# A change to a kernel

A Trainium2 kernel in raw Bass. Each change is traced through the code before it is run; then its result is given, and at the end why.

## The inputs

From the reference program:

~~~python
kernel_name = 'mk_adaln_ffn_d1_seqx_r2_5ca7ce'
_drawn_inputs = setup_inputs
def setup_inputs(seed: int=0):
    np.random.seed(seed)
    _w = jnp.asarray
    def _rec_inputs():
        import jax
        import jax.numpy as jnp
        _rk = jax.random.key(seed)
        x = -7.109e-05 + 0.9999 * jax.random.normal(jax.random.fold_in(_rk, 1), (32, 128, 2048), jnp.float32)
        _lenS = 128 - jax.random.randint(jax.random.fold_in(_rk, 7), (32,), 0, max(1, 128 // 4) + 1, jnp.int32)
        _lenS2 = 128 - jax.random.randint(jax.random.fold_in(_rk, 8), (32,), 0, max(1, 128 // 4) + 1, jnp.int32)
        itok_B_0_30 = jax.random.randint(jax.random.fold_in(_rk, 11), (32,), 0, 31, jnp.int32)
        return (x, itok_B_0_30)
    x, itok_B_0_30 = _rec_inputs()
    def _L0_cond_setup():
        import jax, jax.numpy as jnp
        import numpy as np
        B, C, D, T, S = (64, 128, 128, 2048, 32)
        key = jax.random.key(seed)
        k1, k2, k3 = jax.random.split(key, 3)
        x = jax.random.normal(k1, (B, C, T), dtype=jnp.float32)
        subjects = jax.random.randint(k2, (B,), 0, S, dtype=jnp.int64)
        weights = jax.random.normal(k3, (S, C, D), dtype=jnp.float32) * (1.0 / np.sqrt(C))
        return {'x': x, 'subjects': subjects, 'weights': weights}
    _L0_cond_all = _L0_cond_setup()
    _L0_cond_in = {k: v for k, v in _L0_cond_all.items() if k in ('weights',)}
    del _L0_cond_all
    def _L0_ffn_setup():
        import jax, jax.numpy as jnp
        import numpy as np
        BATCH, TOK, DIM, OUT = (4, 1024, 2048, 2048)
        E, R, TOP_K = (8, 16, 2)
        SCALING = 16.0 / R
        key = jax.random.key(seed)
        ks = jax.random.split(key, 6)
        return {'x': jax.random.normal(ks[0], (BATCH, TOK, DIM), dtype=jnp.float32), 'W_base': jax.random.normal(ks[1], (OUT, DIM), dtype=jnp.float32) / np.sqrt(DIM), 'b_base': jax.random.normal(ks[2], (OUT,), dtype=jnp.float32) * 0.01, 'W_gate': jax.random.normal(ks[3], (E, DIM), dtype=jnp.float32) * 0.01, 'A': jax.random.normal(ks[4], (E, R, DIM), dtype=jnp.float32) / np.sqrt(DIM), 'B': jax.random.normal(ks[5], (OUT, OUT // OUT * R * 0 + R), dtype=jnp.float32)[None].repeat(E, 0) * 0.0 + jax.random.normal(ks[5], (E, OUT, R), dtype=jnp.float32) * 0.02}
    _L0_ffn_all = _L0_ffn_setup()
    _L0_ffn_in = {k: v for k, v in _L0_ffn_all.items() if k in ('W_base', 'b_base', 'W_gate', 'A', 'B')}
    del _L0_ffn_all
    return {'x': x, 'itok_B_0_30': itok_B_0_30, 'L0_cond_weights': _L0_cond_in['weights'], 'L0_ffn_W_base': _L0_ffn_in['W_base'], 'L0_ffn_b_base': _L0_ffn_in['b_base'], 'L0_ffn_W_gate': _L0_ffn_in['W_gate'], 'L0_ffn_A': _L0_ffn_in['A'], 'L0_ffn_B': _L0_ffn_in['B']}
def setup_inputs(seed=0):
    import zlib
    import numpy as np
    out = dict(_drawn_inputs(seed))
    spreads = {}
    factors = {'L0_ffn_b_base': 8.0}
    for name, (base, spread) in spreads.items():
        noise = np.random.default_rng([zlib.crc32(name.encode()), seed]).standard_normal(out[name].shape)
        drawn = base * np.exp(spread * noise) if base else spread * noise
        out[name] = jnp.asarray(drawn.astype(out[name].dtype))
    for name, factor in factors.items():
        out[name] = (out[name] * factor).astype(out[name].dtype)
    return out
~~~

## The kernel

This version passes the check below. Parts that the changes do not touch are left out, as marked.

~~~python
from contextlib import ExitStack
import concourse.bass as bass
from concourse import mybir
P = 128
NB = 32
T = 2048
O = 2048
NP = NB // 2
KH = T // 2
C4 = 4
Q = C4 * P
NSTEP = 2 * NP
E, R = 8, 16
ER = E * R
HW = ER + E
NU = 8
# ... lines 17 to 32 left out
AX_X = mybir.AxisListType.X
NPROD = 7
A11, S1, A12, S2, A22, S4, S3 = range(NPROD)
B11, T1, B21, T2, T4, B22, T3 = range(NPROD)
# ... lines 37 to 40 left out
def adaln_ffn_kernel(nc, x, idx, w_cond, w_base, b_base, w_gate, a_lora, b_lora, out):
    part_dram = nc.dram_tensor("part_scratch", [NB, P, O], F32, kind="Internal").ap()
    h_dram = nc.dram_tensor("h_scratch", [NP, P, 2 * HW], F32, kind="Internal").ap()
    ft_dram = nc.dram_tensor("ft_scratch", [P, 3 * 2 * C4 * HW], F16, kind="Internal").ap()
    bt_dram = nc.dram_tensor("bt_scratch", [P, 2 * O], F16, kind="Internal").ap()
    wt_dram = nc.dram_tensor("wt_scratch", [NPROD, 2, P, 2, C4, Q], F16, kind="Internal").ap()
    inv_dram = nc.dram_tensor("inv_scratch", [P, O], BF16, kind="Internal").ap()
    with ExitStack() as ctx:
# ... lines 49 to 52 left out
        def sem(name):
            return ctx.enter_context(nc.semaphore(name))
        TT = sb("TT", [P, NPROD, 2, 2, C4, Q], F16)
        FT = sb("FT", [P, 3, 2, C4 * HW], F16)
        BT = sb("BT", [P, 2, O], F16)
        bias = BT[:, :, :].rearrange("p s o -> p (s o)").bitcast(F32)
        inv_w = sb("inv_w", [P, O], BF16)
        X = sb("x", [P, 2, KH])
        XP = sb("x_parts", [P, 2, 2, KH], F16)
# ... lines 62 to 69 left out
        late_words = sb("late_words", [P, 1472])
# ... lines 71 to 111 left out
        rest = sb("rest", [P, 2, E])
        rest_max = sb("rest_max", [P, 2, 1])
        pick2 = sb("pick2", [P, 2, E])
        top_p = sb("top_p", [P, 2, E])
        top_sum = sb("top_sum", [P, 2, 1])
        rtop = sb("rtop", [P, 2, 1])
        route = sb("route", [P, 2, E])
        hw_max = sb("hw_max", [P, 2, 1])
        hw_clamped = sb("hw_clamped", [P, 2, 1])
        hw_pow2 = sb("hw_pow2", [P, 2, 1])
        hw_rpow2 = sb("hw_rpow2", [P, 2, 1])
        hw_inv = sb("hw_inv", [P, 2])
        BX = [bank("bank_x0"), bank("bank_x1")]
        BY = [bank("bank_y0"), bank("bank_y1")]
        BZ = bank("bank_z")
        BD = bank("bank_d")
        BC = bank("bank_c")
        BH = bank("bank_h")
        def bank_of(g, i):
            if g == NU // 2:
                return (BX[1], BD)[i % 2]
            if g > NU // 2:
                return (BX[1], BD, BZ, BY[0])[i]
            return (BX[0], BX[1], BY[0], BY[1])[i]
        xr_rows = XR[:, :, :].rearrange("p (s t) n -> p s (t n)", t=2)
        xp_rows = XP[:, :, :, :].rearrange("p a b n -> p (a b n)").bitcast(F32).rearrange("p (s n) -> p s n", s=2)
        af_rows = AF[:, :, :].rearrange("p (s t) n -> p s (t n)", t=2)
        early_rows = [xr_rows[:, 1, :], xr_rows[:, 2, :], bias[:, 0:KH], bias[:, KH:2 * KH]]
# ... lines 140 to 146 stand in the diff
        def t_full(g, q):
            if g >= NU // 2:
                return {T1: slot_rows[:, 8, :], T3: late_words[:, 784:1296], T2: XR[:, 4, :], T4: XR[:, 5, :]}[q]
            return {T1: PC[:, 1, :], T3: PC[:, 2, :], T2: TM[:, 0, :], T4: TM[:, 1, :]}[q]
        WINDOWS = []
        for g in range(NU):
            WINDOWS += [(g, (0, 1, 2, 3))] if g == WHOLE else [(g, (0, 1)), (g, (2, 3))]
        SAVED = (B11, B22, B21, T1, T3, T2, T4)
        full = [AF[:, 2 * i:2 * i + 2, :].rearrange("p a n -> p (a n)") for i in range(2)]
        def window_of(n):
            return WINDOWS[n - 1] if 0 < n <= len(WINDOWS) else (None, ())
        def window_ahead(n):
            return WINDOWS[n] if n < len(WINDOWS) else (None, ())
        def halves(row, chunks):
            return row.rearrange("p (a n) -> p a n", a=2)[:, :, chunks[0] * P:(chunks[-1] + 1) * P]
        def n_window(g, c):
            return 1 + [i for i, (unit, chunks) in enumerate(WINDOWS) if unit == g and c in chunks][0]
        late = [TT[:, q, 1, :, :, :].rearrange("p s c n -> p (s c n)") for q in range(NPROD)]
        a_staged = late[0].bitcast(F32)
        g_staged = late[2].bitcast(F32)[0:E]
        b_staged = late[4].bitcast(F32)
        b_columns = late[5].bitcast(F32)
        b_transposed = late[3].bitcast(F32)
        junk = late[1]
        F_WORDS = 2 * C4 * HW
        F12 = [late[q].bitcast(F32)[:, 0:F_WORDS].rearrange("p (c n) -> p c n", n=HW) for q in (T1, T3)]
        F21 = [late[q].bitcast(F32)[:, F_WORDS:F_WORDS + C4 * HW].rearrange("p (c n) -> p c n", n=HW)
               for q in (T1, T3)]
        BT_first = late[4]
        FT_second = XP[:, :, :, :].rearrange("p a b n -> p (a b n)")[:, 0:3 * 2 * C4 * HW].rearrange(
            "p (f s n) -> p f s n", f=3, s=2)
# ... lines 178 to 184 stand in the diff
        bias_in = sem("bias_in")
        ft_out = sem("ft_out")
        bt_out = sem("bt_out")
        ft_in = sem("ft_in")
        bt_in = sem("bt_in")
        xr_in = [sem(f"xr{i}_in") for i in range(NXR)]
        xr_out = [sem(f"xr{i}_out") for i in range(NXR)]
        bg_rows = [sem(f"bg_rows{i}_in") for i in range(2)]
        bg_sums = sem("bg_sums")
        bg_scaled = sem("bg_scaled")
        bg_rows_scaled = sem("bg_rows_scaled")
        bg_diag = sem("bg_diag")
        bg_spread = sem("bg_spread")
        bg_inv = sem("bg_inv")
        bg_inv_out = sem("bg_inv_out")
        bg_tr = sem("bg_tr")
        bg_copied = sem("bg_copied")
        bg_sum_first = sem("bg_sum_first")
        bg_sum = sem("bg_sum")
        bg_hi = sem("bg_hi")
        bg_lo = sem("bg_lo")
        bg_out = [sem(f"bg_out{i}") for i in range(NPIECE)]
        t_in = [[sem(f"t{i}_{q}_in") for q in range(NPROD)] for i in range(2)]
        inv_in = [sem(f"inv{i}_in") for i in range(2)]
        h_out = sem("h_out")
        h_in = sem("h_in")
        consts = sem("consts")
        pool_chain = sem("pool_chain")
# ... lines 213 to 247 left out
        w_tr = sem("w_tr")
        w_first = sem("w_first")
        w_lo = sem("w_lo")
        w_sum = sem("w_sum")
        w_sum_hi = sem("w_sum_hi")
        w_sum_lo = sem("w_sum_lo")
# ... lines 254 to 263 left out
        f_lo = sem("f_lo")
# ... lines 265 to 274 left out
        NJ = O // P
# ... lines 276 to 295 left out
            return C4 * g + c + 1
        def piece(g, c, part):
            return (2 * (C4 * g + c) + part) % NPIECE
        def piece_turn(g, c, part):
            return 16 * ((2 * (C4 * g + c) + part) // NPIECE + 1)
        def xr_slot(m):
            return m % NXR
        def xr_turn(m):
            return 16 * (m // NXR + 1)
        def tile_of(j):
            s, c = j // 4, j % 4
            return c // 2, s * KH + (c % 2) * Q
        H0_PIECE = piece(NU - 1, C4 - 2, 1)
        assert H0_PIECE == 1
        block = ctx.enter_context(nc.Block())
        @block.sync
        def _(sp):
            def load_x(n):
                p, k = pair(n)
                sp.dma_start(X[:, :, :], x[2 * p:2 * p + 2, :, k * KH:(k + 1) * KH].rearrange("b p t -> p b t")
                             ).then_inc(x_in, 16)
                for i in range(2):
                    b = 2 * p + i
                    row = sp.value_load(idx_sb[0:1, b:b + 1], min_val=0, max_val=w_cond.shape[0] - 1)
                    sp.dma_start(WC[:, i, :], w_cond[bass.ds(row, 1)].rearrange("a c d -> c (a d)")
                                 ).then_inc(wc_in, 16)
            def load_rows(g):
                k, u = g // NU, g % NU
# ... lines 324 to 330 stand in the diff
                for i in range(2):
                    o = s * KH + i * Q + r * P
                    if chunks[0] == 0:
                        sp.dma_start(xp_rows[:, i, :], w_base[o:o + P, KH:T]).then_inc(bg_rows[i], 16)
                    else:
                        sp.dma_start(halves(xp_rows[:, i, :], chunks), halves(w_base[o:o + P, KH:T], chunks)
                                     ).then_inc(bg_rows[i], 16)
            def store_piece(g, c, part):
                s, r = g // 4, g % 4
                sp.wait_ge((bg_hi, bg_lo)[part], n_chunk(g, c))
                at = piece(g, c, part)
                sp.dma_start(wt_dram[:, s, :, part, c, r * P:(r + 1) * P].rearrange("q p n -> p q n"), pieces[:, at, :, :]
                             ).then_inc(bg_out[at], 16)
            def store_inv(g):
                s, r = g // 4, g % 4
                sp.wait_ge(bg_inv, g + 1)
                sp.dma_start(inv_dram[:, s * KH:(s + 1) * KH].rearrange("p (i n) -> p i n", i=2)[:, :, r * P:(r + 1) * P],
                             inv_piece.rearrange("p (i n) -> p i n", i=2)).then_inc(bg_inv_out, 16)
            def load_inv(s):
                sp.dma_start(inv_w[:, s * KH:(s + 1) * KH], inv_dram[:, s * KH:(s + 1) * KH]).then_inc(inv_in[s], 16)
            def load_tile(m):
                n, j = m // 8, m % 8
                p, k = pair(n)
                i, o = tile_of(j)
                src = x if k == 0 else part_dram
                sp.dma_start(XR[:, xr_slot(m), :], src[2 * p + i, :, o:o + Q]).then_inc(xr_in[xr_slot(m)], 16)
            def store_tile(m):
                n, j = m // 8, m % 8
                p, k = pair(n)
                i, o = tile_of(j)
                if k == 1 and j < 4:
                    sp.wait_ge(d_added, 8 * (n - NP) + j + 1)
                elif m < 8 * NSTEP - 1:
                    sp.wait_ge(r_added, m + 1)
                else:
                    sp.wait_ge(last_added, 1)
                dst = part_dram if k == 0 else out
                sp.dma_start(dst[2 * p + i, :, o:o + Q], XR[:, xr_slot(m), :]).then_inc(xr_out[xr_slot(m)], 16)
            sp.dma_start(idx_sb[:, :], idx.rearrange("(a b) -> a b", a=1)).then_inc(idx_in, 16)
            load_rows(0)
            sp.wait_ge(idx_in, 16)
            load_x(0)
            load_rows(1)
            sp.dma_start(a_staged, a_rows).then_inc(a_in, 16)
            sp.dma_start(g_staged, w_gate).then_inc(g_in, 16)
            sp.dma_start(b_staged.rearrange("p (e n) -> p e n", e=E), b_rows).then_inc(b_in, 16)
            for g in range(2, NU // 2):
                sp.wait_ge(w_tr, 4 * (g - 1))
                load_rows(g)
            sp.wait_ge(xp_lo, 2)
            load_rows(4)
# ... lines 382 to 403 stand in the diff
            load_tile(4)
            load_tile(5)
            sp.wait_ge(h_ready, 1)
            sp.dma_start(h_dram[0], h[:, :, :].rearrange("p b n -> p (b n)")).then_inc(h_out, 16)
            for m in range(3):
                sp.wait_ge(xr_out[xr_slot(m)], xr_turn(m))
                load_tile(m + NXR)
            sp.wait_ge(xp_lo, 4)
            load_x(2)
            for n in range(NSTEP):
                p, k = pair(n)
                g, chunks = window_of(n)
                if chunks:
                    if chunks[0] == 0:
                        store_inv(g)
                    store_piece(g, chunks[0], 0)
                    store_piece(g, chunks[0], 1)
                    store_piece(g, chunks[1], 0)
                    if len(chunks) > 2:
                        store_piece(g, chunks[1], 1)
                for j in range(4 if n == 0 else 0, 8):
                    m = 8 * n + j
                    store_tile(m)
                    if len(chunks) == 2 and j == 0:
                        store_piece(g, chunks[1], 1)
                    if n == NP - 1 and j == 0:
                        sp.wait_ge(bg_out[H0_PIECE], piece_turn(NU - 1, C4 - 2, 1))
                        sp.wait_ge(h_out, 16)
                        sp.dma_start(h0[:, :, :].rearrange("p b n -> p (b n)"), h_dram[0]).then_inc(h_in, 16)
                        sp.wait_ge(h_done, NP)
                        sp.wait_ge(ft_out, 16)
                        sp.dma_start(FT[:, :, :, :].rearrange("p f s n -> p (f s n)"), ft_dram).then_inc(ft_in, 16)
# ... lines 436 to 459 left out
                    if n == NP - 1 and j == 3:
                        sp.wait_ge(bg_inv_out, 16 * NU)
# ... lines 462 to 470 left out
        def _(pool):
# ... lines 472 to 483 left out
            def w_lower(g):
                u = g % NU
                for i, q in enumerate((T1, T3, T2, T4)):
                    if g >= NU // 2:
                        pool.wait_ge(w_sum_hi, 4 * g - NU + i + 1)
                    elif q in (T1, T3):
                        pool.wait_ge(w_sum_hi, 2 * g + i + 1)
                    else:
                        pool.wait_ge(w_sum, 4 * g + i + 1)
                        link(nc.gpsimd.tensor_copy(t_dst(q, u, 0), quads(t_full(g, q))))
                    nc.gpsimd.tensor_tensor(t_dst(q, u, 1), quads(t_full(g, q)), t_dst(q, u, 0),
                                            ALU.subtract).then_inc(w_sum_lo, 1)
            def add_bias(m):
                _, o = tile_of(m % 8)
                pool.wait_ge(xr_in[xr_slot(m)], xr_turn(m))
                link(nc.gpsimd.tensor_tensor(XR[:, xr_slot(m), :], XR[:, xr_slot(m), :], bias[:, o:o + Q], ALU.add))
# ... lines 500 to 506 left out
            def split_f_lo(k, dst):
                pool.wait_ge(f_hi, k + 1)
                nc.gpsimd.tensor_tensor(dst[:, 0:2, 1, :].rearrange("p f (c n) -> p f c n", n=HW),
                                        F12[k].rearrange("p (f c) n -> p f c n", f=2),
                                        dst[:, 0:2, 0, :].rearrange("p f (c n) -> p f c n", n=HW), ALU.subtract)
                nc.gpsimd.tensor_tensor(dst[:, 2, 1, :].rearrange("p (c n) -> p c n", n=HW), F21[k],
                                        dst[:, 2, 0, :].rearrange("p (c n) -> p c n", n=HW),
                                        ALU.subtract).then_inc(f_lo, 1)
            def add_r(m):
                n, j = m // 8, m % 8
                if n >= NP:
                    if j >= 4:
                        pool.wait_ge(d_added, 8 * (n - NP) + j + 1)
                    else:
                        pool.wait_ge(xr_in[xr_slot(m)], xr_turn(m))
                pool.wait_ge(r_ready, m + 1)
                nc.gpsimd.tensor_tensor(XR[:, xr_slot(m), :], XR[:, xr_slot(m), :], TM[:, m % 2, :],
                                        ALU.add).then_inc(r_added, 1)
            pool.wait_ge(b_in, 16)
            for k in range(4):
                part = nc.gpsimd.tensor_copy(
                    b_columns[:, k * Q:(k + 1) * Q].rearrange("p (j e r) -> p e j r", j=NJ // 4, e=E),
                    b_staged.rearrange("p (e j r) -> p e j r", e=E, j=NJ)[:, :, k * (NJ // 4):(k + 1) * (NJ // 4), :])
            part.then_inc(b_reordered, 1)
            for g in range(4):
                w_lower(g)
            pool.wait_ge(a_copied, 4)
            pool.wait_ge(f_full, 2)
            for k in range(2):
                ins = nc.gpsimd.tensor_tensor(F21[k], F12[k][:, C4:2 * C4, :], F12[k][:, 0:C4, :], ALU.subtract)
# ... lines 537 to 552 stand in the diff
            for n in range(NSTEP):
                if n < NP:
                    begin = 4 if n == 0 else 0
                    g, chunks = window_of(n)
                    for c in chunks[1:3]:
                        add_up(g, c)
                    add_bias(8 * n + begin)
                    for j in range(begin, 8):
                        if j < 7:
                            add_bias(8 * n + j + 1)
                        add_r(8 * n + j)
                        if j == 0 and len(chunks) > 2:
                            add_up(g, chunks[3])
                else:
                    for j in range(8 if n < NSTEP - 1 else 7):
                        add_r(8 * n + j)
        @block.scalar
        def _(act):
            def split_x_hi(n, i):
                if i == 0:
                    act.wait_ge(x_scaled, n + 1)
                    g, chunks = window_of(n - 1)
                    if chunks:
                        act.wait_ge(bg_tr, n_chunk(g, chunks[-1]))
                    if n == 1:
                        act.wait_ge(w_tr, 4 * 7)
                else:
                    act.wait_ge(xs_added, n + 1)
                nc.scalar.activation(XP[:, 0, i, :], X[:, i, :], ACT.Copy, scale=xw_scale[:, i:i + 1])
                nc.scalar.activation(WCP[:, 0, i, :], WC[:, i, :], ACT.Copy,
                                     scale=xw_scale[:, 2 + i:3 + i]).then_inc(xp_hi, 1)
            def copy_a(n, u):
# ... lines 585 to 587 left out
                if n == 1 and u == 0:
                    act.wait_ge(w_tr, 4 * NU)
# ... lines 590 to 594 left out
            def s_upper(n, q):
                m = NPROD * n + q
                if n == 1 and q == S1:
                    act.wait_ge(w_sum_lo, 4 * (NU - 1) + 1)
                if m >= SLOTS:
                    before = m - SLOTS
                    act.wait_ge(prod_done, n_prod(before // NPROD, 1, before % NPROD))
                if q == S2:
                    act.wait_ge(s_sums, 3 * n + 1)
                elif q == S4:
                    act.wait_ge(s_sums, 3 * n + 2)
                elif q == S3:
                    act.wait_ge(s_sums, 3 * n + 3)
                else:
                    act.wait_ge(af_copied, 4 * n + (U_A11, U_S1, U_A12, None, U_A22)[q] + 1)
                nc.scalar.activation(SO[:, slot(n, q), 0, :, :], quads(AF[:, af_of[q], :]), ACT.Copy).then_inc(s_hi, 1)
            def copy_p(n, s, i):
                par = n % 2
                src, q, at, row = ((BX[s], 0, 0, 0), (BY[1], 1, 1, 1), (BX[s], 3, 0, 0), (BZ, 4, 2, 1))[i]
                act.wait_ge(prod_done, n_prod(n, s, q))
                before = 2 * n + s - 1
                if i == P1_COPY and before >= 0:
                    act.wait_ge(t_done, n_tile(before // 2, before % 2, C12))
                elif i == U2_COPY:
                    act.wait_ge(t_done, n_tile(n, s, C11))
                elif i == P5_COPY and before >= 0:
                    act.wait_ge(t_done, n_tile(before // 2, before % 2, C22))
                elif i == P4_COPY and before >= 0:
                    act.wait_ge(t_done, n_tile(before // 2, before % 2, C21))
                nc.scalar.activation(PC[:, at, :], src[:, :], ACT.Copy,
                                     scale=y_inv[:, par, row:row + 1]).then_inc(p_copied, 1)
# ... lines 626 to 633 stand in the diff
                                               rows_of(g, i).rearrange("p (a c n) -> p a c n", a=2, c=C4), ACT.Abs,
                                               accum_out=row_sum[:, g % 2, i:i + 1])
                ins.then_inc(w_sums, 1)
            def w_upper_first(g):
                k, u = g // NU, g % NU
                s, r = u // 4, u % 4
                act.wait_ge(w_spread, g + 1)
                nc.scalar.copy(inv_w[:, s * KH:(s + 1) * KH].rearrange("p (i n) -> p i n", i=2)[:, :, r * P:(r + 1) * P],
                               BH[:, 0:2 * P].rearrange("p (i n) -> p i n", i=2)).then_inc(w_inv, 1)
                act.wait_ge(w_tr, 4 * g + 1)
                if g > 0:
                    act.wait_ge(w_sum, 4 * g - 2)
                nc.scalar.activation(c12_of(g), bank_of(g, 0)[:, :], ACT.Copy).then_inc(w_first, 1)
                upper(g, 1, B11)
            def upper(g, i, q):
                act.wait_ge(w_tr, 4 * g + i + 1)
                nc.scalar.activation(t_dst(q, g % NU, 0), quads(bank_of(g, i)[:, :]), ACT.Copy).then_inc(w_first, 1)
            def w_upper_rest(g):
                upper(g, 2, B22)
                upper(g, 3, B21)
                if g >= NU // 2:
                    w_upper_sums(g, (T1, T3, T2, T4))
            def w_upper_sums(g, made):
                for i, q in enumerate(made):
                    act.wait_ge(w_sum, 4 * g + i + 1)
                    if g == NU // 2:
                        if q in (T1, T3):
                            act.wait_ge(f_lo, i + 1)
                        elif q == T2:
                            act.wait_ge(b_lo, 1)
                        else:
                            act.wait_ge(bt_out, 16)
                    nc.scalar.activation(t_dst(q, g % NU, 0), quads(t_full(g, q)), ACT.Copy).then_inc(w_sum_hi, 1)
            def w_upper(g):
                w_upper_first(g)
                w_upper_rest(g)
            def sum_rows_ahead(g):
                if g == 0:
                    act.wait_ge(w_sum_lo, 4 * NU)
# ... lines 673 to 676 left out
                for i in range(2):
                    act.wait_ge(bg_rows[i], 16 * n_window(g, 0))
                    ins = nc.scalar.activation(late_words[:, 0:KH].bitcast(F16)[:, i * KH:(i + 1) * KH],
                                               xp_rows[:, i, :], ACT.Abs, accum_out=row_sum[:, 0, i:i + 1])
                ins.then_inc(bg_sums, 1)
            def scale_rows_ahead(g, chunks):
                act.wait_ge(bg_scaled, g + 1)
                for i in range(2):
                    act.wait_ge(bg_rows[i], 16 * n_window(g, chunks[0]))
                    rows = halves(xp_rows[:, i, :], chunks)
# ... lines 687 to 700 left out
            def upper_chunk(g, c):
# ... lines 702 to 706 left out
                at = piece(g, c, 0)
                if piece_turn(g, c, 0) > 16:
                    act.wait_ge(bg_out[at], piece_turn(g, c, 0) - 16)
                nc.scalar.activation(pieces[:, at, :, :], full[c % 2][:, P:8 * P].rearrange("p (q n) -> p q n", q=NPROD),
                                     ACT.Copy).then_inc(bg_hi, 1)
            def load_weights(s, q):
                act.wait_ge(prod_done, n_prod(NP - 1, s, q))
                if s == 1 and q == 0:
                    for part in range(2):
                        act.wait_ge(bg_out[piece(NU - 1, C4 - 1, part)], piece_turn(NU - 1, C4 - 1, part))
                    act.wait_ge(bg_out[piece(NU - 1, C4 - 2, 1)], piece_turn(NU - 1, C4 - 2, 1))
# ... lines 718 to 731 left out
            sum_rows(0)
            w_upper_first(0)
            sum_rows(1)
            w_upper_rest(0)
            act.wait_ge(a_in, 16)
            nc.scalar.activation(junk[:, 0:T], a_staged, ACT.Abs, accum_out=agb_sum[:, 0:1]).then_inc(agb_sums, 1)
            w_upper_sums(0, (T1, T3))
# ... lines 739 to 742 left out
            w_upper_rest(1)
            sum_rows(2)
            w_upper_sums(1, (T1, T3))
# ... lines 746 to 750 left out
            w_upper_first(2)
            sum_rows(3)
            w_upper_rest(2)
            copy_features(1)
            act.wait_ge(g_tr, 1)
            for k in range(2):
                nc.scalar.activation(F12[k][:, :, ER:HW],
                                     BC[:, k * 8 * E:(k + 1) * 8 * E].rearrange("p (c n) -> p c n", c=8),
                                     ACT.Copy).then_inc(f_full, 1)
            w_upper_sums(2, (T1, T3))
            copy_features(2)
            w_upper_first(3)
            lift_s(0, U_A11, A11)
            w_upper_rest(3)
            w_upper_sums(3, (T1, T3))
            copy_features(3)
            lift_s(0, U_S1, S1)
            sum_rows(4)
            act.wait_ge(agb_diag, 3)
            nc.scalar.activation(BT_first[:, 0:O], b_transposed, ACT.Copy, scale=b_scale[:, 0:1]).then_inc(b_hi, 1)
            lift_s(0, U_A12, A12)
            s_upper(0, S2)
            lift_s(0, U_A22, A22)
            act.wait_ge(f_sum, 1)
            split_f_hi(0, FT[:, :, :, :])
            act.wait_ge(cond_done, 4)
            split_f_hi(1, FT_second)
            s_upper(0, S4)
# ... lines 779 to 797 stand in the diff
            copy_p(0, 1, P5_COPY)
            lift_s(1, U_A11, A11)
            lift_s(1, U_S1, S1)
            copy_p(0, 1, U2_COPY)
            lift_s(1, U_A12, A12)
            s_upper(1, S2)
            lift_s(1, U_A22, A22)
            sum_rows_ahead(0)
            copy_p(0, 1, P4_COPY)
            scale_rows_ahead(*window_ahead(0))
            s_upper(1, S4)
            s_upper(1, S3)
            for n in range(1, NSTEP):
                more = n + 1 < NSTEP
                g, chunks = window_of(n)
                whole = len(chunks) > 2
                fresh = n == NP - 1
                def paced(s, q):
                    if fresh:
                        load_weights(s, q)
                if chunks and chunks[0] == 0:
                    copy_inv_ahead(g)
                copy_p(n, 0, P1_COPY)
                if n == NP:
                    load_weights(1, 3)
                if n >= NP:
                    act.wait_ge(shifted_ready, n - NP + 1)
                    nc.scalar.activation(exps[:, :, :], shifted[:, :, :], ACT.Exp).then_inc(exps_ready, 1)
# ... lines 826 to 898 left out
        def _(dve):
# ... lines 900 to 907 left out
            def find_maxima(n):
                if n > 0:
                    dve.wait_ge(amax_tr, n)
                dve.wait_ge(x_in, 16 * (n + 1))
                nc.vector.tensor_reduce(amax[:, 0:2], X[:, :, :], AX_X, ALU.max, apply_absolute_value=True)
                dve.wait_ge(wc_in, 32 * (n + 1))
                nc.vector.tensor_reduce(amax[:, 2:4], WC[:, :, :], AX_X, ALU.max,
                                        apply_absolute_value=True).then_inc(amax_ready, 1)
            def find_top(n):
                dve.wait_ge(amax_tr, n + 1)
                link(nc.vector.tensor_reduce(amax_top[:, :], BC[0:4, 0:P], AX_X, ALU.max))
                power_of_two(top_pow2[:, :], amax_top[:, :], top_clamped[:, :])
                if n > 0:
                    dve.wait_ge(amax_spread, n)
                nc.vector.tensor_scalar(top_diag[:, :], ident[0:4, 0:4], top_pow2[:, :], None,
                                        ALU.mult).then_inc(amax_top_ready, 1)
            def scale_x(n):
# ... lines 925 to 928 left out
                nc.vector.tensor_tensor(X[:, 1, 0:Q], X[:, 1, 0:Q], X[:, 1, Q:KH], ALU.add).then_inc(xs_added, 1)
                link(nc.vector.scalar_tensor_tensor(out=y_inv[:, n % 2, :], in0=pow2[:, 0:2], scalar=Y_UNIT,
                                                    in1=pow2[:, 2:4], op0=ALU.mult, op1=ALU.mult))
            def split_x_lo(n, i):
                dve.wait_ge(xp_hi, 2 * n + i + 1)
                nc.vector.scalar_tensor_tensor(out=XP[:, 1, i, :], in0=X[:, i, :], scalar=xw_scale[:, i:i + 1],
# ... lines 935 to 951 left out
            def finish(n, s, c):
                m = 8 * n + 4 * s + c
                src, at, q, copy, op = ((BY[0], 0, 2, P1_COPY, ALU.add), (BY[1], 0, 5, U2_COPY, ALU.add),
# ... lines 955 to 962 left out
                nc.vector.scalar_tensor_tensor(out=TM[:, m % 2, :], in0=src[:, :],
                                               scalar=y_inv[:, n % 2, c // 2:c // 2 + 1],
                                               in1=PC[:, at, :], op0=ALU.mult, op1=op).then_inc(t_done, 1)
# ... lines 966 to 990 left out
            def wide(t):
                return t[:, :, :].to_broadcast([P, 2, E])
# ... lines 993 to 1018 left out
            def weigh_features(n):
                if n > NP:
                    dve.wait_ge(hwT_filled, n - NP)
                for i in range(2):
                    ins = nc.vector.tensor_tensor(
                        hw[:, i, :].rearrange("p (e r) -> p e r", e=E),
                        h[:, i, 0:ER].rearrange("p (e r) -> p e r", e=E),
                        route[:, i, :].rearrange("p (e a) -> p e a", a=1).to_broadcast([P, E, R]), ALU.mult)
                link(ins)
                link(nc.vector.tensor_tensor(hw[:, :, :], hw[:, :, :],
                                             inv_b[:, :].rearrange("p (a n) -> p a n", a=1).to_broadcast([P, 2, P]),
# ... lines 1030 to 1036 left out
                nc.vector.scalar_tensor_tensor(out=hw[:, :, :], in0=hw[:, :, :], scalar=TOP,
                                               in1=hw_rpow2[:, :, :].to_broadcast([P, 2, P]),
# ... lines 1039 to 1054 left out
            def w_scales(g):
# ... lines 1056 to 1058 left out
                if g > 1:
                    dve.wait_ge(w_tr, 4 * (g - 1))
# ... lines 1061 to 1071 left out
            def w_sums_and_lower(g):
                w_first_sum(g)
                w_other_sums(g)
            def w_first_sum(g):
# ... lines 1076 to 1079 left out
                nc.vector.tensor_tensor(t_full(g, T1), c12_of(g), q11[:, :], ALU.subtract).then_inc(w_sum, 1)
                lower(g, B11, q11)
            def w_other_sums(g):
                q22, q21 = [bank_of(g, i) for i in (2, 3)]
                dve.wait_ge(w_first, 4 * g + 3)
                if g > 0:
                    dve.wait_ge(w_sum_lo, 4 * g - 2)
                nc.vector.tensor_tensor(t_full(g, T3), q22[:, :], c12_of(g), ALU.subtract).then_inc(w_sum, 1)
                if g > 0:
                    dve.wait_ge(w_sum_lo, 4 * g - 1)
                dve.wait_ge(w_sum, 4 * g + 1)
                nc.vector.tensor_tensor(t_full(g, T2), q22[:, :], t_full(g, T1), ALU.subtract).then_inc(w_sum, 1)
                lower(g, B22, q22)
                dve.wait_ge(w_first, 4 * g + 4)
                if g > 0:
                    dve.wait_ge(w_sum_lo, 4 * g)
                dve.wait_ge(w_sum, 4 * g + 3)
                nc.vector.tensor_tensor(t_full(g, T4), t_full(g, T2), q21[:, :], ALU.subtract).then_inc(w_sum, 1)
                lower(g, B21, q21)
# ... lines 1099 to 1118 left out
            def lower_chunk(g, c):
# ... lines 1120 to 1122 left out
                at = piece(g, c, 1)
                if piece_turn(g, c, 1) > 16:
                    dve.wait_ge(bg_out[at], piece_turn(g, c, 1) - 16)
                nc.vector.tensor_tensor(pieces[:, at, :, :], full[c % 2][:, P:8 * P].rearrange("p (q n) -> p q n", q=NPROD),
# ... lines 1127 to 1137 left out
            find_maxima(0)
            w_first_sum(0)
            find_top(0)
            w_scales(1)
            w_other_sums(0)
# ... lines 1143 to 1157 left out
            w_other_sums(1)
# ... lines 1159 to 1163 left out
            copy_b(2)
            w_other_sums(2)
            copy_b(3)
            w_first_sum(3)
            dve.wait_ge(b_copied, 4)
            link(nc.vector.tensor_reduce(agb_sum[:, 2:3], b_transposed, AX_X, ALU.max, apply_absolute_value=True))
            w_other_sums(3)
            s_lower(0, A11)
            dve.wait_ge(agb_spread, 1)
            agb_scales(2)
            nc.vector.tensor_scalar(b_scale[:, :], agb_rpow2[:, :], TOP, None, ALU.mult)
            nc.vector.tensor_scalar(agb_diag_inv[:, 0:P], ident[:, :], agb_pow2[:, :], 1.0 / TOP,
                                    ALU.mult, ALU.mult).then_inc(agb_diag, 1)
            s_lower(0, S1)
            sum_s2(0)
            w_scales(4)
            s_lower(0, A12)
            s_lower(0, S2)
            sum_s4_s3(0)
            s_lower(0, A22)
            s_lower(0, S4)
            s_lower(0, S3)
            w_first_sum(4)
            dve.wait_ge(b_hi, 1)
            nc.vector.scalar_tensor_tensor(out=BT_first[:, O:2 * O], in0=b_transposed, scalar=b_scale[:, :],
                                           in1=BT_first[:, 0:O], op0=ALU.mult, op1=ALU.subtract).then_inc(b_lo, 1)
            w_scales(5)
            w_other_sums(4)
# ... lines 1192 to 1208 stand in the diff
            split_x_lo(1, 1)
            features(0)
            finish(0, 1, C11)
            s_lower(1, A11)
            s_lower(1, S1)
            sum_s2(1)
            s_lower(1, A12)
            s_lower(1, S2)
            sum_s4_s3(1)
            s_lower(1, A22)
            finish(0, 1, C12)
            scales_ahead(0)
            s_lower(1, S4)
            s_lower(1, S3)
            find_maxima(2)
            finish(0, 1, C21)
            finish(0, 1, C22)
            for n in range(1, NSTEP):
                more, second = n + 1 < NSTEP, n >= NP
                g, chunks = window_of(n)
                whole = len(chunks) > 2
                ahead, ahead_chunks = window_ahead(n)
                if chunks:
                    add_up_first(g, chunks[0])
                if not second:
                    find_top(n + 1)
                features(n)
                if second and more:
                    find_top(n + 1)
                if second:
# ... lines 1239 to 1296 left out
                if n + 2 < NSTEP:
                    find_maxima(n + 2)
# ... lines 1299 to 1305 left out
        def _(pe):
# ... lines 1307 to 1317 left out
            def w_quad(g, i):
# ... lines 1319 to 1323 left out
                late_unit = NU // 2
# ... lines 1325 to 1342 left out
                mm.then_inc(w_tr, 1)
            def w_quads(g):
                spread(g)
                for i in range(4):
                    w_quad(g, i)
# ... lines 1348 to 1357 left out
            def product(n, s, q):
# ... lines 1359 to 1361 left out
                if n == 0:
                    unit = NU // 2 * (s + 1) - 1
# ... lines 1364 to 1428 left out
            def turn_chunk(g, c):
# ... lines 1430 to 1434 left out
                for i, (block_of, half) in enumerate(((1, 0), (0, 0), (1, 1), (0, 1))):
                    mm = nc.tensor.transpose(BD[:, i * P:(i + 1) * P],
                                             xp_rows[:, block_of, half * Q + c * P:half * Q + (c + 1) * P], ident[:, :])
# ... lines 1438 to 1474 left out
            w_quads(0)
            transpose_maxima(0)
            spread_maxima(0)
            w_quads(1)
# ... lines 1479 to 1485 left out
            w_quads(2)
# ... lines 1487 to 1495 left out
            w_quads(3)
            transpose_b(3)
            pe.wait_ge(f_full, 2)
            cond(0, U_A11)
            transpose_a(3)
            cond(0, U_S1)
            product(0, 0, 0)
            cond(0, U_A12)
            cond(0, U_A22)
            product(0, 0, 1)
            spread(4)
            w_quad(4, 0)
            pe.wait_ge(agb_diag, 3)
            pe.wait_ge(b_copied, 4)
            nc.tensor.matmul(BD[:, 0:P], ones[:, :], agb_diag_inv[:, 0:P], start=True, stop=True).then_inc(agb_spread, 1)
            w_quad(4, 1)
            product(0, 0, 2)
            w_quad(4, 2)
            w_quad(4, 3)
            product(0, 0, 3)
            pe.wait_ge(a_copied, 4)
            product(0, 0, 4)
            spread(5)
            w_quad(5, 0)
            w_quad(5, 1)
            product(0, 0, 5)
            w_quad(5, 2)
            w_quad(5, 3)
            spread(6)
            w_quad(6, 0)
            w_quad(6, 1)
# ... lines 1527 to 1534 stand in the diff
            make_features(0)
            for q in range(NPROD):
                product(0, 1, q)
                if 0 < q < 5:
                    cond(1, (None, U_A11, U_S1, U_A12, U_A22)[q])
            spread_ahead(0)
            for n in range(1, NSTEP):
                more, second = n + 1 < NSTEP, n >= NP
                g, chunks = window_of(n)
                ahead, ahead_chunks = window_ahead(n)
                product(n, 0, 0)
                if chunks:
                    turn_chunk(g, chunks[0])
                make_features(n)
                if more:
                    transpose_maxima(n + 1)
                if chunks:
                    turn_chunk(g, chunks[1])
                for q in range(1, NPROD):
                    product(n, 0, q)
                    if len(chunks) > 2 and q < 3:
                        turn_chunk(g, chunks[q + 1])
                    if q == 2 and more:
                        spread_maxima(n + 1)
                    if q == 4 and second:
                        transpose_hw(n)
                    if more and (0, q) in cond_after(n):
# ... lines 1562 to 1576 left out
_OUTS = [((NB, P, O), 'float32')]
# ... lines 1578 to 1595 left out
~~~

## The check

Each version is built for the chip and then run in the instruction-level simulator with its race detector on. The run must end, and the outputs must be finite and agree with the reference within bounds. A version can fail by a data race, a semaphore race, a deadlock, NaN or inf, wrong values, a read of memory that it has not written, or a refusal by the build. The simulator fills memory that was never written with NaN and refuses most reads of bytes that still belong to an earlier tile.

## Change 1, to the kernel above

~~~diff
--- before.py
+++ after.py
@@ -140,7 +140,9 @@
         def rows_of(g, i):
             if g < NU // 2:
                 return early_rows[(2 * g + i) % 4]
-            return (X, af_rows, xp_rows, af_rows)[g - NU // 2][:, i, :]
+            if g == NU // 2 + 1:
+                return bias[:, i * KH:(i + 1) * KH]
+            return (X, None, X, af_rows)[g - NU // 2][:, i, :]
         slot_rows = SO[:, :, :, :, :].rearrange("p s a c n -> p s (a c n)").bitcast(F32)
         def c12_of(g):
             return slot_rows[:, 7, :] if g >= NU // 2 else PC[:, 0, :]
@@ -178,7 +180,7 @@
         idx_in = sem("idx_in")
         x_in = sem("x_in")
         wc_in = sem("wc_in")
-        stage_in = [sem(f"stage{i}_in") for i in range(8)]
+        stage_in = [sem(f"stage{i}_in") for i in range(10)]
         a_in = sem("a_in")
         g_in = sem("g_in")
         b_in = sem("b_in")
@@ -324,7 +326,7 @@
                 s, r = u // 4, u % 4
                 for i in range(2):
                     o = s * KH + i * Q + r * P
-                    at = (2 * g + i) % 4 + 4 * (g // (NU // 2))
+                    at = 8 + i if g == NU - 1 else (2 * g + i) % 4 + 4 * (g // (NU // 2))
                     sp.dma_start(rows_of(g, i), w_base[o:o + P, k * KH:(k + 1) * KH]).then_inc(stage_in[at], 16)
             def load_rows_ahead(g, chunks):
                 s, r = g // 4, g % 4
@@ -382,22 +384,22 @@
             for m in range(2):
                 load_tile(m)
             sp.wait_ge(w_tr, 4 * (NU // 2))
-            sp.dma_start(bias, b_base.rearrange("(a o) -> a o", a=1).to_broadcast([P, O])).then_inc(bias_in, 16)
+            load_rows(5)
             for m in range(2, 4):
                 load_tile(m)
             sp.wait_ge(s_lo, NPROD)
-            load_rows(5)
-            sp.wait_ge(f_lo, 2)
-            sp.dma_start(ft_dram, FT_second.rearrange("p f s n -> p (f s n)")).then_inc(ft_out, 16)
+            load_rows(7)
             sp.wait_ge(b_lo, 1)
             sp.dma_start(bt_dram, BT_first).then_inc(bt_out, 16)
             sp.wait_ge(w_tr, 4 * 5)
+            load_rows(6)
+            sp.wait_ge(f_lo, 2)
+            sp.dma_start(ft_dram, FT_second.rearrange("p f s n -> p (f s n)")).then_inc(ft_out, 16)
+            sp.wait_ge(w_tr, 4 * 6)
+            sp.dma_start(bias, b_base.rearrange("(a o) -> a o", a=1).to_broadcast([P, O])).then_inc(bias_in, 16)
+            sp.wait_ge(w_tr, 4 * 7)
             load_x(1)
-            sp.wait_ge(ft_out, 16)
-            load_rows(6)
             store_tile(0)
-            sp.wait_ge(w_tr, 4 * 6)
-            load_rows(7)
             for m in range(1, 4):
                 store_tile(m)
             sp.wait_ge(w_sum_lo, 4 * NU)
@@ -537,16 +539,16 @@
             ins.then_inc(f_sum, 1)
             split_f_lo(0, FT[:, :, :, :])
             split_f_lo(1, FT_second)
+            w_lower(4)
+            w_lower(5)
             pool.wait_ge(bias_in, 16)
             add_bias(0)
+            add_r(0)
             add_bias(1)
-            w_lower(4)
-            add_r(0)
+            add_r(1)
+            w_lower(6)
             add_bias(2)
-            w_lower(5)
-            add_r(1)
             add_bias(3)
-            w_lower(6)
             add_r(2)
             add_r(3)
             w_lower(7)
@@ -626,8 +628,8 @@
             def sum_rows(g):
                 k, u = g // NU, g % NU
                 for i in range(2):
-                    at = (2 * g + i) % 4 + 4 * (g // (NU // 2))
-                    act.wait_ge(stage_in[at], 16 * (g % (NU // 2) // 2 + 1))
+                    at = 8 + i if g == NU - 1 else (2 * g + i) % 4 + 4 * (g // (NU // 2))
+                    act.wait_ge(stage_in[at], 16 if g == NU - 1 else 16 * (g % (NU // 2) // 2 + 1))
                     junk_at = ((B22, B11) if g >= NU // 2 else (B11, T1))[i]
                     ins = nc.scalar.activation(SO[:, 7 + i, :, :, :].rearrange("p a c n -> p (a c) n") if g == NU // 2 else
                                                TT[:, junk_at, u // 4, :, :, u % 4 * P:(u % 4 + 1) * P],
@@ -779,19 +781,22 @@
             s_upper(0, S3)
             act.wait_ge(agb_spread, 2)
             nc.scalar.copy(inv_b[:, :], BD[:, 0:ER]).then_inc(agb_inv, 1)
+            sum_rows(5)
             copy_p(0, 0, P1_COPY)
             w_upper_first(4)
             copy_p(0, 0, P5_COPY)
-            sum_rows(5)
-            w_upper_rest(4)
+            upper(4, 2, B22)
+            upper(4, 3, B21)
+            sum_rows(6)
+            w_upper_sums(4, (T1, T3, T2, T4))
             copy_p(0, 0, U2_COPY)
             copy_p(0, 0, P4_COPY)
             w_upper_first(5)
-            sum_rows(6)
+            sum_rows(7)
             w_upper_rest(5)
-            sum_rows(7)
             w_upper(6)
             w_upper(7)
+            act.wait_ge(ft_out, 16)
             split_x_hi(1, 0)
             split_x_hi(1, 1)
             copy_p(0, 1, P1_COPY)
@@ -1192,17 +1197,18 @@
             dve.wait_ge(w_sum_lo, 4 * (NU // 2))
             finish(0, 0, C11)
             w_first_sum(5)
-            find_maxima(1)
             w_scales(6)
             w_other_sums(5)
             finish(0, 0, C12)
             w_first_sum(6)
             w_scales(7)
             w_other_sums(6)
-            find_top(1)
             finish(0, 0, C21)
             finish(0, 0, C22)
             w_first_sum(7)
+            find_maxima(1)
+            w_other_sums(7)
+            find_top(1)
             scale_x(1)
             w_other_sums(7)
             split_x_lo(1, 0)
@@ -1527,8 +1533,8 @@
             product(0, 0, 6)
             w_quad(6, 2)
             w_quad(6, 3)
+            w_quads(7)
             transpose_maxima(1)
-            w_quads(7)
             spread_maxima(1)
             pe.wait_ge(f_lo, 1)
             pe.wait_ge(w_inv, NU)
~~~

### Trace

1. Hunks in order.
 - `rows_of`: unit 5 reads `bias` rows, units 4 and 6 read `X`, unit 7 reads `af_rows`. `xp_rows` no longer stages weights here.
 - `stage_in` grows to 10; `load_rows` and `sum_rows` give unit 7 indices 8 and 9.
 - SP: order becomes rows 5, rows 7, `bt_dram`, rows 6, `ft_dram`, bias, `load_x(1)`, stores.
 - Pool: `w_lower(4)` and `w_lower(5)` move ahead of `bias_in`; `add_r`/`add_bias` are reshuffled around `w_lower(6)`.
 - ACT: `sum_rows(5..7)` move; `w_upper_rest(4)` is unrolled; a new `ft_out` wait precedes `split_x_hi(1, 0)`.
 - DVE: `find_maxima(1)` and `find_top(1)` move behind `w_first_sum(7)`; a line `w_other_sums(7)` is added.
 - PE: `w_quads(7)` now precedes `transpose_maxima(1)`.

2. Staging semaphores. Unit 4 gives (8+i)%4+4 = 4, 5, wait 16. Unit 5 gives 6, 7, wait 16. Unit 6 gives 4, 5, wait 16*(2//2+1) = 32. Unit 7 uses 8, 9, wait 16, one load each. SP and ACT use the same expression, so the counts agree.

3. Are the new row buffers free at their loads?
 - Unit 5 into `bias`: the earlier contents were units 1 and 3, and `sp.wait_ge(w_tr, 4 * (NU // 2))` stands before it.
 - Unit 7 into `AF`: `s_lo` at 7 precedes it, the guard that the old unit 5 load had.
 - Unit 6 into `X`: `w_tr` 20 means unit 4's quads are done.
 - The real bias: `w_tr` 24, unit 5's quads done.
 - `load_x(1)`: `w_tr` 28, unit 6's quads done.
 
 The ACT reads of these rows in `sum_rows` come before the unit's spread and transposes, whose waits lie in left-out lines.

4. `XP` and `ft_out`. The old SP wait on `ft_out` protected `FT_second` inside `XP` before unit 6's rows went there. Now the next writer of `XP` is `split_x_hi(1, 0)` on ACT, and `act.wait_ge(ft_out, 16)` precedes it. `ft_out` has one increment of 16 from one DMA. That closes it.

5. Does the new order lock up? ACT's `sum_rows(5)` needs only SP's rows 5, behind `w_tr` 16. Rows 7 need `s_lo`. `b_lo` on SP comes after DVE's `w_first_sum(4)`, which needs `w_upper_first(4)`; ACT reaches that before `sum_rows(6)`, and `sum_rows(6)` needs `w_tr` 20. PE's unit 4 quads 2 and 3 need the banks of quads 0 and 1 read, and `w_first_sum(4)` covers the DVE side. No circle shows.

6. Pool: `bias_in` needs `w_tr` 24, which is unit 5 and needs no `add_r`. DVE's `finish(0, 0, C21)` (m=2, `TM` slot 0) presumably waits for `add_r(0)`, its wait being left out; Pool runs `add_r(0)` after `w_lower(5)` and bias, neither of which needs C21. `w_lower(6)` needs ACT's `w_upper(6)`, which follows `sum_rows(7)`, whose load is early. No circle here either.

7. DVE tail and PE. `find_maxima(1)` needs `x_in` 32, so `load_x(1)`, so `w_tr` 28; PE reaches that in `w_quad(6, 3)`. `transpose_maxima(1)` follows `w_quads(7)`, whose four banks are distinct: `(BX[1], BD, BZ, BY[0])`. `find_top(1)` needs that transpose, and DVE has already issued `find_maxima(1)`. The order proceeds.

8. The DVE list after the change reads: `w_first_sum(7)`, `find_maxima(1)`, `w_other_sums(7)`, `find_top(1)`, `scale_x(1)`, `w_other_sums(7)`, `split_x_lo(1, 0)`. The last `w_other_sums(7)` is a context line that the diff did not remove. Header counts confirm it: 17 old lines, minus 2, plus 3, gives 18. Unit 7's sums therefore run twice. Is the second run harmless?

9. Semaphore values on the second run. The first run takes `w_sum` from 29 to 32. The second waits `w_first` 31 and 32 and `w_sum_lo` 4*7-2 = 26, 27 and 28, and `w_sum` 29 and 31. Every one was already met by the first run, so the second blocks nowhere on these and raises `w_sum` to 35. The `w_sum_lo` values 26 to 28 speak of Pool having finished unit 6, not unit 7.

10. What do those writes meet? The second run writes `t_full(7, T3)` = `late_words[:, 784:1296]`, then `T2` and `T4` in `XR[:, 4, :]` and `XR[:, 5, :]`. The consumers of the first run's values are ACT, `nc.scalar.activation(t_dst(q, g % NU, 0), quads(t_full(g, q)), ...)`, after `w_sum` 30 to 32, and Pool's `w_lower(7)`, which reads the same `t_full` after `w_sum_hi` 4*7-8+i+1 = 21 to 24. Pool reaches `w_lower(7)` only after `add_r(2)` and `add_r(3)`.

11. Does anything between the two runs order those reads before the rewrite? `find_top(1)` waits on PE's `amax_tr`; the printed PE order has `w_quads(7)`, `transpose_maxima(1)`, `spread_maxima(1)`, none of which needs Pool's unit 7 work. Part of `scale_x` is left out, but its chain is the spread of the maxima. The wait that would prove the reads done is `w_sum_lo` 30 or above, and `w_other_sums(7)` asks for at most 28. The Trainium skill states that engines run in parallel and synchronize only through semaphores. So DVE's second write of T3, T2 and T4 is unordered with Pool's reads.

12. Further damage. The second run re-reads `BZ` and `BY[0]` and repeats `lower(7, B22, ...)` and `lower(7, B21, ...)` into `TT`. PE's `product(0, 1, q)` reads `TT` half 1 and, judging by `copy_p`, ends in `BX`, `BY` and `BZ`. Its exact waits are left out, but they were sized for one run. `XR` slots 4 and 5 are also reloaded by `load_tile(4)` after `w_sum_lo` 32, which does not wait for the second T2 and T4 writes.

13. Weighing. The waits do not close a cycle, and the moved loads have guards. The repeated `w_other_sums(7)` rewrites live operands with no ordering against Pool, ACT or the tile DMA. Since T3 is rewritten with the same bytes while the banks still hold, values may survive at first, but a race detector should report the accesses. Wrong values come second. The forecast is a data race.

Verdict before the run: it fails with a data race (chance of passing: 4 in 100).

### Result

The version failed with a data race.

~~~text
RaceCondition: Single-core race (core 0)
WRITE(late_words) without proper synchronization with prior op READ(late_words) which is Pool instruction #72, but this WRITE is only synchronized with Pool instructions through #66.
Prior Instruction I-2459 :  PL TensorTensor wait:S[w_sum_hi]>=22 out=[dt.float16@TT_set+55680:[[57344, 128], [512, 4], [1, 128]]] in=[dt.float32@late_words_set+784:[[1472, 128], [1, 512]], dt.float16@TT_set+53632:[[57344, 128], [512, 4], [1, 128]]] op=AluOpType.subtract  update:S[w_sum_lo]++1
Current Instruction I-6543 : DVE TensorTensor wait:S[w_sum_lo]>=26 out=[dt.float32@late_words_set+784:[[1472, 128], [1, 512]]] in=[dt.float32@bank_z_set:[[512, 128], [1, 512]], dt.float32@s_parts_set+3584:[[4608, 128], [1, 512]]] op=AluOpType.subtract  update:S[w_sum]++1
~~~

## Trying a fix

Steps 8 to 11 found this fault. Pool #72, I-2459, is the subtract of `w_lower(7)` on T3, waiting for `w_sum_hi` 22. The DVE write I-6543 waits only for `w_sum_lo` 26, and the message says that this covers Pool through #66. The repair must leave one run of unit 7's sums.

~~~diff
--- before.py
+++ after.py
@@ -1211,5 +1211,4 @@
             find_top(1)
             scale_x(1)
-            w_other_sums(7)
             split_x_lo(1, 0)
             split_x_lo(1, 1)
~~~

One call of `w_other_sums(7)` remains, at the new place before `find_top(1)`, so `w_sum` ends at 32 and nothing rewrites T3, T2 or T4 while Pool and ACT read them. The moved order is kept. The failing run already reached the second call, so the first call and the waits of DVE before it can be met. What remains is a fault hidden later, around the `X` reload, `XP` or `AF`; the printed guards there look complete. Chance of passing: 86 in 100.

The patched version passed the check.

The run confirms that the sums of unit 7, made once at the new place, pass in the simulator; the patched version was not run on a chip. The patch cures the fault and gives up no part of the change. The try says that 26 "covers Pool through #66". By Pool's printed order #66 is the last subtraction of `w_lower(6)`, count 28, which the first call had waited for; 26 is #64.

## Why change 1 failed

The deciding rule is the Trainium skill's: engines synchronize only through semaphores. Before the change one call of `w_other_sums(7)` ran. Units 4 to 7 share the `t_full` locations, so its waits for unit 6's counts proved that the previous user was done.

On a chip the race is real. T3 may be rewritten with equal bytes, but the repeated T2 and T4 writes are also unordered with the tile loads into `XR`, and can destroy x data there. Not run.

The trace in hindsight. The forecast was right. Steps 8 to 11 decided it, and their counts hold.

Step 12 holds in part. It says "`XR` slots 4 and 5 are also reloaded by `load_tile(4)`"; that call fills one slot, and `load_tile(5)` fills the other.

Step 12's PE waits, step 6's `finish` wait and step 11's `scale_x` rested on left-out lines. The message settles that nothing in `scale_x` ordered Pool's read. The patched version has none of step 12's repeated accesses. Its pass also supports the no-deadlock conclusions of steps 5 to 7 in the simulator.

To carry over. When a diff moves calls within one engine's list, write out the resulting list and look for a call left in both places; a counted wait written for one execution can let the second through before the first one's readers finish.
